# A change to a kernel

A Trainium2 kernel in raw Bass. Each change is traced through the code before it is run; then its result is given, and at the end why.

## The inputs

From the reference program:

~~~python
kernel_name = 'mk_recurrent_d1_jaxref_r4_81f34e'
~~~

The reference program's inputs, by name, type and shape:

~~~text
L0_attn_x: float32 [16, 512, 256]
L0_attn_conv_dw_w: float32 [256, 1, 3]
L0_attn_conv_dw_b: float32 [256]
L0_attn_conv_pw_w: float32 [256, 256]
L0_attn_conv_pw_b: float32 [256]
L0_attn_conv_norm_g: float32 [256]
L0_attn_gru_norm_g: float32 [256]
L0_attn_gru_w: float32 [512, 256]
L0_attn_ff_norm_g: float32 [256]
L0_attn_ff_w1: float32 [1024, 256]
L0_attn_ff_b1: float32 [1024]
L0_attn_ff_w2: float32 [256, 1024]
L0_attn_ff_b2: float32 [256]
L0_ffn_w_gate: float32 [704, 256]
L0_ffn_w_up: float32 [704, 256]
L0_ffn_w_down: float32 [256, 704]
~~~

## The kernel

This version passes the check below. Parts that the changes do not touch are left out, as marked.

~~~python
import concourse.bass as bass
from concourse import mybir
from contextlib import ExitStack
F32 = mybir.dt.float32
F32R = mybir.dt.float32r
BF16 = mybir.dt.bfloat16
I16 = mybir.dt.uint16
ALU = mybir.AluOpType
ACT = mybir.ActivationFunctionType
AX = mybir.AxisListType
P = 128
LN_EPS = 1e-5
NORM_FLOOR_SQ = 1e-24
FP4_BLOCK = 16
FP4_MAX = 6.0
SCALE_FLOOR = 1e-12
ROUND_MAGIC = 1.5 * 2.0 ** 22
NUDGE = 1.0 + 2.0 ** -22
class Steps:
    def __init__(self, sem):
        self.sem, self.base, self.n = sem, 0, 0
    def start(self, base):
        self.base, self.n = base, 0
    def mark(self, instruction):
        self.n += 1
        instruction.then_inc(self.sem, 1)
        return self.base + self.n
def mixed_recurrent_kernel(nc, x, columns, pw_t, gru_t, w1_t, w2_t, w_gate, w_up, w_down, identity, out):
    B, L, D = x.shape
    T = L // P
    KD = D // P
    NF = w1_t.shape[1]
    KF = NF // P
    NI = w_gate.shape[0]
    HALF = NI // 2
    KI = -(-NI // P)
    LAST = NI - (KI - 1) * P
    NBD, NBI = D // FP4_BLOCK, NI // FP4_BLOCK
    NFULL = NI // P
    WT = 2 * NFULL + 1
    assert B % 2 == 0 and 2 * LAST == P and KD == 2 and T == 4
    ctx = ExitStack()
    with ctx:
        def sb(name, shape, dt=F32):
            return ctx.enter_context(nc.sbuf_tensor(name, shape, dt))
        def ps(name, shape, dt=F32):
            return ctx.enter_context(nc.psum_tensor(name, shape, dt))
        def sem(name):
            return ctx.enter_context(nc.semaphore(name))
        ident = sb("ident", [P, P])
# ... lines 51 to 56 left out
        biases = cols[:, KD * 6:KD * 9].rearrange("p (a k) -> p a k", k=KD)
        b1c = cols[:, KD * 9:KD * 9 + KF]
        pw = sb("pw", [P, KD, D])
# ... lines 60 to 66 left out
        dn = sb("dn", [P, KI, D])
        x_in = sb("x_in", [P, T, D])
        x_res = sb("x_res", [P, 2, T, D])
        stats = sb("stats", [P, T, 6])
        moments = sb("moments", [P, T, 2])
        ln_in = sb("ln_in", [P, T])
        rstd = sb("rstd", [P, T])
        rms_t = sb("rms_t", [P, 3, T])
        rms0 = sb("rms0", [P, T])
        xn = sb("xn", [P, T, D])
        xc = sb("xc", [P, T, D])
        xq = sb("xq", [P, T, D])
        xn_t = sb("xn_t", [P, KD, L])
        y = sb("y", [P, KD, L])
        xq_hi = sb("xq_hi", [P, KD, L], F32R)
        xq_lo = sb("xq_lo", [P, KD, L], F32R)
        x1 = sb("x1", [P, KD, L])
        sq = sb("sq", [P, KD, L])
        sqs = sb("sqs", [P, L])
        ss_row = sb("ss_row", [P, T])
# ... lines 87 to 93 left out
        x2 = sb("x2", [P, KD, L])
# ... lines 95 to 114 left out
        gu_ps = ps("gu_ps", [P, 2, 2, 512])
        w_ps = ps("w_ps", [P, 4, 512])
        ld_x = sem("x_loaded")
        xres_ready = sem("xres_ready")
# ... lines 119 to 131 left out
        stats_ready = sem("stats_ready")
        rstd_ready = sem("rstd_ready")
        rms0_ready = sem("rms0_ready")
        xn_ready = sem("xn_ready")
        xc_ready = sem("xc_ready")
        xq_ready = sem("xq_ready")
        xnt_done = sem("xnt_done")
        xct_done = sem("xct_done")
        xqt_done = sem("xqt_done")
        xnt_ready = sem("xnt_ready")
        y0_ready = sem("y0_ready")
        y_ready = sem("y_ready")
        xqhi_ready = sem("xqhi_ready")
        xqlo_ready = sem("xqlo_ready")
        pw_done = sem("pw_done")
        x1_ready = sem("x1_ready")
        sq_ready = sem("sq_ready")
        sqs_ready = sem("sqs_ready")
        ss_done = sem("ss_done")
        ss_ready = sem("ss_ready")
# ... lines 152 to 161 left out
        x2_ready = sem("x2_ready")
# ... lines 163 to 166 left out
        sg_ready = sem("sg_ready")
# ... lines 168 to 180 left out
        x_v = x.rearrange("b (t p) d -> b p t d", p=P)
# ... lines 182 to 184 left out
        def ff1_bank(j):
            return gu_ps[:, 1 - j // 2 % 2, j % 2, :]
# ... lines 187 to 199 left out
        def over_chunks(engine, body):
            body(0, 0, False, True)
            with engine.Fori(0, (B - 2) // 2) as i:
                body(i * 2 + 1, 1, True, True)
                body(i * 2 + 2, 0, True, True)
            return body(B - 1, 1, True, False)
        @block.sync
        def _(sp):
            sp.dma_start(x_in[:], x_v[0]).then_inc(ld_x, 16)
            sp.dma_start(gu_rows[:, 0:NFULL, :],
                         w_gate[0:NFULL * P, :].rearrange("(t p) d -> p t d", p=P)).then_inc(ld_gu, 16)
            sp.dma_start(gu_rows[:, NFULL:2 * NFULL, :],
                         w_up[0:NFULL * P, :].rearrange("(t p) d -> p t d", p=P)).then_inc(ld_gu, 16)
            sp.dma_start(gu_rows[0:LAST, WT - 1, :], w_gate[NFULL * P:NI, :]).then_inc(ld_gu, 16)
            sp.dma_start(gu_rows[LAST:P, WT - 1, :], w_up[NFULL * P:NI, :]).then_inc(ld_gu, 16)
            sp.dma_start(dn_rows, w_down.rearrange("(t p) n -> p t n", p=P)).then_inc(ld_dn, 16)
            sp.dma_start(w1_f, w1_t.rearrange("(t p) n -> p t n", p=P)).then_inc(ld_w1, 16)
            sp.dma_start(w2[:], w2_t.rearrange("(t p) n -> p t n", p=P)).then_inc(ld_w2, 16)
            def load(c):
                sp.wait_ge(xn_ready, c)
                sp.wait_ge(xres_ready, c)
                sp.dma_start(x_in[:], x_v[c]).then_inc(ld_x, 16)
            def store(c):
                sp.wait_ge(out_ready, c + 1)
                sp.dma_start(out_v[c], o[:]).then_inc(stored, 16)
            load(1)
            load(2)
            with sp.Fori(0, B - 3) as i:
                store(i)
                load(i + 3)
            store(B - 3)
            store(B - 2)
            for t in range(T):
                sp.wait_ge(last_ready, t + 1)
                sp.dma_start(out_v[B - 1][:, t, :], o[:, t, :]).then_inc(stored, 16)
            sp.wait_ge(stored, 16 * (B - 1 + T) + 16)
        @block.gpsimd
        def _(pool):
            steps = Steps(pool_step)
            nc.gpsimd.memset(ones[:], 1.0)
            constants = steps.mark(nc.gpsimd.memset(neg_half[:], -0.5))
            nc.gpsimd.memset(hq[:, :, NI:KI * P], 0.0).then_inc(constants_ready, 1)
            pool.wait_ge(pool_step, constants)
            def layernorm_scales(c, base):
                steps.start(base)
                pool.wait_ge(stats_ready, c + 1)
                TT = nc.gpsimd.tensor_tensor
                TT(rstd[:], ln_in[:], neg_half[:], ALU.pow).then_inc(rstd_ready, 1)
                pool.wait_ge(rstd_ready, c + 1)
                n = steps.mark(TT(rms_t[:, 1, :], rms_t[:, 0, :], rstd[:], ALU.mult))
                pool.wait_ge(pool_step, n)
                n = steps.mark(TT(rms_t[:, 2, :], rms_t[:, 1, :], rstd[:], ALU.mult))
                pool.wait_ge(pool_step, n)
                TT(rms0[:], rms_t[:, 2, :], neg_half[:], ALU.pow).then_inc(rms0_ready, 1)
            def rms_scale(n):
                pool.wait_ge(ss_ready, n + 1)
                nc.gpsimd.tensor_tensor(inv_rms[:], ss_row[:], neg_half[:], ALU.pow).then_inc(inv_ready, 1)
            def output_sum(c, parity):
                pool.wait_ge(sg_ready, T * (c + 1))
                pool.wait_ge(xres_ready, c + 1)
                nc.gpsimd.tensor_tensor(o[:], o[:], x_res[:, parity], ALU.add).then_inc(out_ready, 1)
            layernorm_scales(0, 1)
            for j, (_, src, hi, lo) in enumerate(scaled_weights):
                for k in range(KD):
                    pool.wait_ge(whi_ready, KD * j + k + 1)
                    nc.gpsimd.tensor_tensor(lo[:, k, :], src[:, k, :], hi[:, k, :].bitcast(F32),
                                            ALU.subtract).then_inc(wlo_ready, 1)
            def body(c, parity, tail, front):
                rms_scale(c * 2)
                if front:
                    layernorm_scales(c + 1, 1 + (c + 1) * 2)
                rms_scale(c * 2 + 1)
                if tail:
                    output_sum(c - 1, 1 - parity)
            over_chunks(pool, body)
        @block.vector
        def _(dve):
            V = nc.vector
            steps = Steps(dve_step)
            def blocks(ap, nb):
                return ap.rearrange("p (b k) -> p b k", k=FP4_BLOCK)
            def spread(ap, nb):
                return ap.unsqueeze(2).to_broadcast([P, nb, FP4_BLOCK])
            def fp4_scales(src, nb):
                am, scale, wide, inv = q_amax[:, 0:nb], q_scale[:, 0:nb], q_wide[:, 0:nb], q_inv[:, 0:nb]
                s = steps.mark(V.tensor_reduce(am, blocks(src, nb), AX.X, ALU.max, apply_absolute_value=True))
                dve.wait_ge(dve_step, s)
                s = steps.mark(V.tensor_scalar(wide, am, 1.0 / FP4_MAX * NUDGE, SCALE_FLOOR * NUDGE,
                                               ALU.mult, ALU.max))
                V.tensor_scalar(scale, am, 1.0 / FP4_MAX, SCALE_FLOOR, ALU.mult, ALU.max)
                dve.wait_ge(dve_step, s)
                return steps.mark(V.reciprocal(inv, wide))
            def fp4_ratios(src, nb, scales):
                dve.wait_ge(dve_step, scales)
                return steps.mark(V.tensor_tensor(blocks(q_y[:, 0:nb * FP4_BLOCK], nb), blocks(src, nb),
                                                  spread(q_inv[:, 0:nb], nb), ALU.mult))
            def fp4_round(nb, ratios):
                n = nb * FP4_BLOCK
                yv, ev, mv = q_y[:, 0:n], q_e[:, 0:n], q_m[:, 0:n]
                high_half = yv.bitcast(I16).rearrange("p (n h) -> p n h", h=2)[:, :, 1]
                dve.wait_ge(dve_step, ratios)
                s = steps.mark(V.tensor_scalar(ev.bitcast(I16), high_half, 0x7F80, None, ALU.bitwise_and))
                dve.wait_ge(dve_step, s)
                s = steps.mark(V.tensor_scalar(mv, ev, 1.0, ROUND_MAGIC, ALU.max, ALU.mult))
                dve.wait_ge(dve_step, s)
                s = steps.mark(V.tensor_tensor(yv, yv, mv, ALU.add))
                dve.wait_ge(dve_step, s)
                return steps.mark(V.tensor_tensor(yv, yv, mv, ALU.subtract))
            def fp4_values(dst, nb, rounded):
                dve.wait_ge(dve_step, rounded)
                return V.tensor_tensor(blocks(dst, nb), blocks(q_y[:, 0:nb * FP4_BLOCK], nb),
                                       spread(q_scale[:, 0:nb], nb), ALU.mult)
            def quantise(src, dst, nb):
                rounded = fp4_round(nb, fp4_ratios(src, nb, fp4_scales(src, nb)))
                return fp4_values(dst, nb, rounded)
            def front_moments(c):
                dve.wait_ge(ld_x, 16 * (c + 1))
                for t in range(T):
                    last = V.bn_stats(stats[:, t, :], x_in[:, t, :])
                s = steps.mark(last)
                dve.wait_ge(dve_step, s)
                V.memset(carrier[:], 0.0)
                for t in range(T):
                    last = V.bn_aggr(moments[:, t, :], stats[:, t, :])
                s = steps.mark(last)
                dve.wait_ge(dve_step, s)
                var = moments[:, :, 1]
                V.tensor_scalar(ln_in[:], var, 1.0, LN_EPS, ALU.mult, ALU.add)
                V.tensor_scalar(rms_t[:, 0, :], var, float(D), NORM_FLOOR_SQ * LN_EPS, ALU.mult,
                                ALU.max).then_inc(stats_ready, 1)
            def front_rows(c):
                dve.wait_ge(rstd_ready, c + 1)
                dve.wait_ge(xnt_done, KD * c)
                for t in range(T):
                    last = V.tensor_scalar(xn[:, t, :], x_in[:, t, :], moments[:, t, 0:1],
                                           rstd[:, t:t + 1], ALU.subtract, ALU.mult)
                last.then_inc(xn_ready, 1)
                dve.wait_ge(xn_ready, c + 1)
                dve.wait_ge(rms0_ready, c + 1)
                dve.wait_ge(xct_done, KD * c)
                for t in range(T):
                    last = V.tensor_scalar(xc[:, t, :], xn[:, t, :], rms0[:, t:t + 1], float(D) ** 0.5,
                                           ALU.mult, ALU.mult)
                last.then_inc(xc_ready, 1)
            def front_fp4(c):
                dve.wait_ge(xqt_done, KD * c)
                flat = lambda a: a[:].rearrange("p t d -> p (t d)")
                quantise(flat(xn), flat(xq), T * NBD).then_inc(xq_ready, 1)
            def front_taps(c):
                for k in range(KD):
                    dve.wait_ge(y0_ready, KD * c + k + 1)
                    tap = lambda j: w_ps[:, k, 0:L - (2 - j)]
                    s = steps.mark(V.scalar_tensor_tensor(y[:, k, 1:L], tap(1), dww[:, k, 1:2], y[:, k, 1:L],
                                                          ALU.mult, ALU.add))
                    dve.wait_ge(dve_step, s)
                    V.scalar_tensor_tensor(y[:, k, 2:L], tap(0), dww[:, k, 0:1], y[:, k, 2:L],
                                           ALU.mult, ALU.add).then_inc(y_ready, 1)
            def front_fp4_low(c):
                for k in range(KD):
                    dve.wait_ge(xqhi_ready, KD * c + k + 1)
                    V.tensor_tensor(xq_lo[:, k, :], gu_ps[:, 1, k, :], xq_hi[:, k, :].bitcast(F32),
                                    ALU.subtract).then_inc(xqlo_ready, 1)
            def hidden(c, t, h):
                dve.wait_ge(silu_ready, 2 * T * c + 2 * t + h + 1)
                V.tensor_tensor(hid[:, t, h * HALF:(h + 1) * HALF], sl[:, h, :],
                                gu_ps[:, h, 1, 0:HALF], ALU.mult).then_inc(hid_ready, 1)
            def hidden_scales(c, t):
                dve.wait_ge(hid_ready, 2 * T * c + 2 * t + 2)
                return fp4_scales(hid[:, t, :], NBI)
            def hidden_values(c, t, rounded):
                dve.wait_ge(hqt_done, KD + T * c + t - 1)
                fp4_values(hq[:, t % 2, 0:NI], NBI, rounded).then_inc(hq_ready, 1)
            def add_squares(n):
                dve.wait_ge(sq_ready, KD * (n + 1))
                V.tensor_tensor(sqs[:], sq[:, 0, :], sq[:, 1, :], ALU.add).then_inc(sqs_ready, 1)
            def clamp_sums(n, bank):
                dve.wait_ge(ss_done, n + 1)
                V.tensor_scalar(ss_row[:], bank[:, 0:T], 1.0 / D, NORM_FLOOR_SQ / D, ALU.mult,
                                ALU.max).then_inc(ss_ready, 1)
            def scaled(n, src, bank):
                dve.wait_ge(bc_done, n + 1)
                for k in range(KD):
                    V.tensor_tensor(xs[:, k, :], bank, src[:, k, :], ALU.mult).then_inc(xs_ready, 1)
            def scaled_low(n):
                for k in range(KD):
                    dve.wait_ge(xshi_ready, KD * n + k + 1)
                    V.tensor_tensor(xs_lo[:, k, :], xs[:, k, :], xs_hi[:, k, :].bitcast(F32),
                                    ALU.subtract).then_inc(xslo_ready, 1)
            def conv_residual(c):
                for k in range(KD):
                    dve.wait_ge(pw_done, KD * c + k + 1)
                    dve.wait_ge(xnt_ready, KD * c + k + 1)
                    V.scalar_tensor_tensor(x1[:, k, :], w_ps[:, k, :], biases[:, 1, k:k + 1], xn_t[:, k, :],
                                           ALU.add, ALU.add).then_inc(x1_ready, 1)
            def recurrence(c):
                for k in range(KD):
                    dve.wait_ge(sigh_ready, KD * c + k + 1)
                    V.scalar_tensor_tensor(cand[:, k, :], gu_ps[:, k, 1, :], 0.5, cand[:, k, :],
                                           ALU.add, ALU.max).then_inc(cand_ready, 1)
                    dve.wait_ge(cand_ready, KD * c + k + 1)
                    s = steps.mark(V.tensor_tensor(cand[:, k, :], cand[:, k, :], take[:, k, :], ALU.mult))
                    dve.wait_ge(dve_step, s)
                    s = steps.mark(V.tensor_tensor_scan(x2[:, k, :], keep[:, k, :], cand[:, k, :], 0.0,
                                                        ALU.mult, ALU.add))
                    dve.wait_ge(dve_step, s)
                    V.tensor_tensor(x2[:, k, :], x2[:, k, :], x1[:, k, :], ALU.add).then_inc(x2_ready, 1)
            def weight_low(p):
                dve.wait_ge(wqhi_ready, p + 1)
                for (lo, src), (hi, _) in zip(weight_places(p, gu_lo), weight_places(p, gu_hi)):
                    last = V.tensor_tensor(lo, src, hi.bitcast(F32), ALU.subtract)
                last.then_inc(wqlo_ready, 1)
            def output(c, t, bank):
                dve.wait_ge(ff2_done, T * c + t + 1)
                if t == 0:
                    dve.wait_ge(stored, 16 * c + 16)
                V.tensor_tensor(o[:, t, :], bank[:, 0:D], g[:, t, :], ALU.mult).then_inc(sg_ready, 1)
            V.memset(carrier[:], 0.0).then_inc(stored, 16)
            dve.wait_ge(ld_const, 32)
# ... lines 418 to 440 left out
            def down_weight(e):
                dve.wait_ge(wqt_done, NFULL + e)
                quantise(dn_rows[:, e, :], hq[:, e, 0:NI], NBI).then_inc(wq_ready, 1)
            prologue_steps = steps.n
            quant = 8
            chunk_steps = 4 * quant + 2 * KD + (2 + quant) + KD
            first_steps = chunk_steps - quant // 2
            def body(c, parity, tail, front):
                steps.start(prologue_steps + first_steps + (c - 1) * chunk_steps if tail else prologue_steps)
                if tail:
                    hidden_values(c - 1, 1, fp4_round(NBI, steps.base))
                conv_residual(c)
                hidden(c, 0, 0)
                hidden(c, 0, 1)
                if tail:
                    scales = hidden_scales(c - 1, 2)
                hidden(c, 1, 0)
                add_squares(c * 2)
                hidden(c, 1, 1)
                if tail:
                    ratios = fp4_ratios(hid[:, 2, :], NBI, scales)
                else:
                    down_weight(0)
                clamp_sums(c * 2, w_ps[:, 0, :])
# ... lines 465 to 469 left out
                    scales = hidden_scales(c - 1, 3)
                hidden(c, 2, 1)
                if tail:
                    ratios = fp4_ratios(hid[:, 3, :], NBI, scales)
                else:
                    down_weight(1)
                scaled(c * 2, x1, w_ps[:, 1, :])
                if tail:
                    dve.wait_ge(dve_step, ratios)
                hidden(c, 3, 0)
                scaled_low(c * 2)
                if tail:
                    rounded = fp4_round(NBI, ratios)
                hidden(c, 3, 1)
                if tail:
                    hidden_values(c - 1, 3, rounded)
                if front:
                    front_moments(c + 1)
                recurrence(c)
                add_squares(c * 2 + 1)
                if tail:
                    output(c - 1, 0, w_ps[:, 0, :])
                clamp_sums(c * 2 + 1, gu_ps[:, 0, 0, :])
                if front:
                    front_rows(c + 1)
                scales = hidden_scales(c, 0)
                scaled(c * 2 + 1, x2, gu_ps[:, 0, 1, :])
                scaled_low(c * 2 + 1)
                if tail:
                    output(c - 1, 1, w_ps[:, 1, :])
                ratios = fp4_ratios(hid[:, 0, :], NBI, scales)
                hidden_values(c, 0, fp4_round(NBI, ratios))
                if tail:
                    output(c - 1, 2, w_ps[:, 2, :])
                    output(c - 1, 3, w_ps[:, 3, :])
                if front:
                    front_fp4(c + 1)
                    front_taps(c + 1)
                ratios = fp4_ratios(hid[:, 1, :], NBI, hidden_scales(c, 1))
                if front:
                    front_fp4_low(c + 1)
                    assert steps.n == (chunk_steps if tail else first_steps), steps.n
                return ratios
            ratios = over_chunks(dve, body)
# ... lines 514 to 516 left out
                hidden_values(B - 1, t, fp4_round(NBI, ratios))
            for t in range(T):
                dve.wait_ge(g_ready, T * (B - 1) + t + 1)
                output(B - 1, t, gu_ps[:, t // 2, t % 2, :])
                dve.wait_ge(sg_ready, T * (B - 1) + t + 1)
                if t == 0:
                    dve.wait_ge(xres_ready, B)
                V.tensor_tensor(o[:, t, :], o[:, t, :], x_res[:, 1, t, :], ALU.add).then_inc(last_ready, 1)
        @block.scalar
        def _(act):
            A = nc.scalar
            act.dma_start(cols[:], columns).then_inc(ld_const, 16)
            act.dma_start(ident[:], identity).then_inc(ld_const, 16)
            act.dma_start(pw[:], pw_t.rearrange("(t p) n -> p t n", p=P)).then_inc(ld_pw, 16)
            act.dma_start(gru_f, gru_t.rearrange("(t p) n -> p t n", p=P)).then_inc(ld_gru, 16)
            def front_xn(c):
                for k in range(KD):
                    act.wait_ge(xnt_done, KD * c + k + 1)
                    act.wait_ge(x1_ready, KD * c)
                    A.copy(xn_t[:, k, :], w_ps[:, 2 + k, :]).then_inc(xnt_ready, 1)
                for k in range(KD):
                    act.wait_ge(xct_done, KD * c + k + 1)
                    act.wait_ge(pw_done, KD * c)
                    A.activation(y[:, k, :], w_ps[:, k, :], ACT.Identity, bias=biases[:, 0, k:k + 1],
                                 scale=dww[:, k, 2:3]).then_inc(y0_ready, 1)
            def front_xq(c):
                for k in range(KD):
                    act.wait_ge(xqt_done, KD * c + k + 1)
                    act.wait_ge(gu_done, 2 * T * c)
                    A.copy(xq_hi[:, k, :], gu_ps[:, 1, k, :]).then_inc(xqhi_ready, 1)
            def squares(n, ready, c, src):
                for k in range(KD):
                    act.wait_ge(ready, KD * c + k + 1)
                    act.wait_ge(sqs_ready, n)
                    A.activation(sq[:, k, :], src[:, k, :], ACT.Square).then_inc(sq_ready, 1)
            def silu_gate(c, t, halves=(0, 1)):
                for h in halves:
                    n = 2 * T * c + 2 * t + h
                    act.wait_ge(gu_done, n + 1)
                    if not (isinstance(c, int) and n < 2):
                        act.wait_ge(hid_ready, n - 1)
                    A.activation(sl[:, h, :], gu_ps[:, h, 0, 0:HALF], ACT.Silu).then_inc(silu_ready, 1)
            def high_part(n, readers):
                for k in range(KD):
                    act.wait_ge(xs_ready, KD * n + k + 1)
                    act.wait_ge(*readers)
                    A.copy(xs_hi[:, k, :], xs[:, k, :]).then_inc(xshi_ready, 1)
            def hq_columns(c, t):
                act.wait_ge(hqt_done, KD + T * c + t + 1)
                act.wait_ge(dn_done, T * c + t)
                A.copy(hq_t[:], w_ps[:, 2:4, :].rearrange("p b n -> p (b n)")[:, 0:KI * P]
                       .rearrange("p (k n) -> p k n", n=P)).then_inc(hqt_ready, 1)
            def silu_f(c, t, bank=w_ps[:, 2, :]):
                act.wait_ge(dn_done, T * c + t + 1)
                if t == 0:
                    act.wait_ge(sg_ready, T * c)
                A.activation(g[:, t, :], bank[:, 0:D], ACT.Silu).then_inc(g_ready, 1)
            def gate(c, k):
                act.wait_ge(gate_done, KD * c + k + 1)
                act.wait_ge(x2_ready, KD * c)
                A.activation(keep[:, k, :], gu_ps[:, k, 0, :], ACT.Sigmoid, scale=-1.0)
                A.activation(take[:, k, :], gu_ps[:, k, 0, :], ACT.Sigmoid).then_inc(coef_ready, 1)
                act.wait_ge(hidden_done, KD * c + k + 1)
                A.activation(cand[:, k, :], gu_ps[:, k, 1, :], ACT.Sigmoid).then_inc(sigh_ready, 1)
            def biased_residual(c):
                for k in range(KD):
                    act.wait_ge(ff2_done, T * c)
                    A.activation(x2b[:, k, :], x2[:, k, :], ACT.Identity,
                                 bias=biases[:, 2, k:k + 1]).then_inc(x2b_ready, 1)
            def gelus(c, tiles):
                act.wait_ge(ff2_done, T * c)
                for j in tiles:
                    act.wait_ge(ff1_done, KF * c + j + 1)
                    A.activation(act1[:, j, :], ff1_bank(j), ACT.Gelu,
                                 bias=b1c[:, j:j + 1]).then_inc(gelu_ready, 1)
            def keep_x(c, parity):
                act.wait_ge(ld_x, 16 * (c + 1))
                if not (isinstance(c, int) and c < 2):
                    act.wait_ge(out_ready, c - 1)
                A.copy(x_res[:, parity], x_in[:]).then_inc(xres_ready, 1)
            act.wait_ge(ld_const, 32)
            act.wait_ge(small_ready, 1)
            keep_x(0, 0)
            front_xn(0)
            for j, (load, src, _, _) in enumerate(scaled_weights):
                act.wait_ge(load, 16)
                for k in range(KD):
                    A.activation(src[:, k, :], src[:, k, :], ACT.Copy,
                                 scale=gains[:, 1 + j, k:k + 1]).then_inc(wscaled, 1)
            for j, (_, src, hi, _) in enumerate(scaled_weights):
                for k in range(KD):
                    act.wait_ge(wscaled, KD * j + k + 1)
                    A.copy(hi[:, k, :], src[:, k, :]).then_inc(whi_ready, 1)
            front_xq(0)
            for p in range(NFULL + 1):
                act.wait_ge(wqt_done, p + 1)
                for hi, src in weight_places(p, gu_hi):
                    last = A.copy(hi, src)
                last.then_inc(wqhi_ready, 1)
            def down_columns(e):
                act.wait_ge(hqt_done, e + 1)
                A.copy(dn[:, :, e * P:(e + 1) * P],
                       w_ps[:, 2:4, :].rearrange("p b n -> p (b n)")[:, 0:KI * P]
                       .rearrange("p (k n) -> p k n", n=P)).then_inc(dnt_ready, 1)
            def body(c, parity, tail, front):
                silu_gate(c, 0)
                if tail:
                    hq_columns(c - 1, 1)
                squares(c * 2, x1_ready, c, x1)
                silu_gate(c, 1)
                if tail:
                    silu_f(c - 1, 1)
                silu_gate(c, 2)
                if tail:
                    hq_columns(c - 1, 2)
                else:
                    down_columns(0)
                high_part(c * 2, (ff1_done, KF * c))
                silu_gate(c, 3, (0,))
                if tail:
                    silu_f(c - 1, 2)
                else:
                    down_columns(1)
                silu_gate(c, 3, (1,))
                gate(c, 0)
                gate(c, 1)
                if tail:
                    hq_columns(c - 1, 3)
                squares(c * 2 + 1, x2_ready, c, x2)
                if tail:
                    silu_f(c - 1, 3)
                high_part(c * 2 + 1, (hidden_done, KD * (c + 1)))
                biased_residual(c)
                gelus(c, range(KF // 2))
                if front:
                    front_xn(c + 1)
                gelus(c, range(KF // 2, KF))
                hq_columns(c, 0)
                if front:
                    front_xq(c + 1)
                silu_f(c, 0, w_ps[:, 2 if front else 0, :])
                if front:
                    keep_x(c + 1, 1 - parity)
            over_chunks(act, body)
            for t in range(1, T):
# ... lines 662 to 664 left out
        def _(pe):
            M = nc.tensor
            def product(psum, left, right, first, last):
                if isinstance(left, tuple):
                    terms = ((left[0], right[0]), (left[0], right[1]), (left[1], right[0]))
                else:
                    terms = ((left, right),)
                for i, (l, r) in enumerate(terms):
                    done = M.matmul(psum, l, r, start=first and i == 0, stop=last and i == len(terms) - 1)
                return done
            def front_transposes(c, src, ready, k, bank, done):
                pe.wait_ge(ready, c + 1)
                for t in range(T):
                    last = M.transpose(bank[:, t * P:(t + 1) * P], src[:, t, k * P:(k + 1) * P], ident[:])
                last.then_inc(done, 1)
            def front_xc(c):
                for k in range(KD):
                    front_transposes(c, xc, xc_ready, k, w_ps[:, k, :], xct_done)
            def pointwise(c):
                for e in range(KD):
                    pe.wait_ge(y_ready, KD * (c + 1))
                    for k in range(KD):
                        last = product(w_ps[:, e, :], pw[:, k, e * P:(e + 1) * P], y[:, k, :], k == 0, k == KD - 1)
                    last.then_inc(pw_done, 1)
            def gate_up(c, t, h):
                n = 2 * T * c + 2 * t + h
                if t == 0:
                    pe.wait_ge(xqhi_ready, KD * (c + 1))
                    pe.wait_ge(xqlo_ready, KD * (c + 1))
                    pe.wait_ge(gelu_ready, KF * c)
                else:
                    pe.wait_ge(hid_ready, n - 1)
                tok = slice(t * P, (t + 1) * P)
                for u in range(2):
                    cut = slice(u * NI + h * HALF, u * NI + (h + 1) * HALF)
                    for k in range(KD):
                        last = product(gu_ps[:, h, u, 0:HALF], (xq_hi[:, k, tok], xq_lo[:, k, tok]),
                                       (gu_hi[:, k, cut], gu_lo[:, k, cut]), k == 0, k == KD - 1)
                last.then_inc(gu_done, 1)
            def sum_squares(n, bank, free):
                pe.wait_ge(sqs_ready, n + 1)
                pe.wait_ge(*free)
                for t in range(T):
                    last = M.matmul(bank[:, t:t + 1], sqs[:, t * P:(t + 1) * P], ones[:, 0:1],
                                    start=True, stop=True)
                last.then_inc(ss_done, 1)
            def spread_scale(n, bank, free):
                pe.wait_ge(inv_ready, n + 1)
                pe.wait_ge(*free)
                for t in range(T):
                    last = M.transpose(bank[:, t * P:(t + 1) * P], inv_rms[:, t:t + 1].to_broadcast([P, P]),
                                       ident[:])
                last.then_inc(bc_done, 1)
            def hq_transposes(c, t, free):
                pe.wait_ge(hq_ready, T * c + t + 1)
                pe.wait_ge(*free)
                for k in range(KI):
                    last = M.transpose(w_ps[:, 2 + k // 4, k % 4 * P:(k % 4 + 1) * P],
                                       hq[:, t % 2, k * P:(k + 1) * P], ident[:])
                last.then_inc(hqt_done, 1)
            def down(c, t, bank=w_ps[:, 2, :]):
                pe.wait_ge(hqt_ready, T * c + t + 1)
                for k in range(KI):
                    rows = P if k < KI - 1 else LAST
                    last = product(bank[:, 0:D], hq_t[0:rows, k, :], dn[0:rows, k, :], k == 0, k == KI - 1)
                last.then_inc(dn_done, 1)
            def gru(c, k):
                pe.wait_ge(xshi_ready, KD * (2 * c + 1))
                pe.wait_ge(xslo_ready, KD * (2 * c + 1))
                pe.wait_ge(hid_ready, 2 * T * (c + 1) - 1 + k)
                for which, done in ((1, gate_done), (0, hidden_done)):
                    at = which * D + k * P
                    for q in range(KD):
                        last = product(gu_ps[:, k, 1 - which, :],
                                       (gru_hi[:, q, at:at + P], gru_lo[:, q, at:at + P]),
                                       (xs_hi[:, q, :], xs_lo[:, q, :]), q == 0, q == KD - 1)
                    last.then_inc(done, 1)
            def ff1(c, tiles):
                pe.wait_ge(xshi_ready, KD * (2 * c + 2))
                pe.wait_ge(xslo_ready, KD * (2 * c + 2))
                for j in tiles:
                    if j >= 4:
                        pe.wait_ge(gelu_ready, KF * c + j - 3)
                    for q in range(KD):
                        last = product(ff1_bank(j),
                                       (w1_hi[:, q, j * P:(j + 1) * P], w1_lo[:, q, j * P:(j + 1) * P]),
                                       (xs_hi[:, q, :], xs_lo[:, q, :]), q == 0, q == KD - 1)
                    last.then_inc(ff1_done, 1)
            def ff2(c, t, bank, free):
                pe.wait_ge(gelu_ready, KF * (c + 1))
                pe.wait_ge(x2b_ready, KD * (c + 1))
                if free:
                    pe.wait_ge(*free)
                tok = slice(t * P, (t + 1) * P)
                for k in range(KD):
                    M.matmul(bank[:, k * P:(k + 1) * P], x2b[:, k, tok], ident[:], is_transpose=True,
                             start=k == 0, stop=False)
                for j in range(KF):
                    last = product(bank[:, 0:D], act1[:, j, tok], w2[:, j, :], False, j == KF - 1)
                last.then_inc(ff2_done, 1)
            pe.wait_ge(ld_const, 32)
            for k in range(KD):
                front_transposes(0, xn, xn_ready, k, w_ps[:, 2 + k, :], xnt_done)
            front_xc(0)
            for k in range(KD):
                front_transposes(0, xq, xq_ready, k, gu_ps[:, 1, k, :], xqt_done)
            pe.wait_ge(ld_pw, 16)
            pointwise(0)
            for p in range(NFULL + 1):
                tiles = min(2, WT - 2 * p)
                pe.wait_ge(wq_ready, p + 1)
                if p < 2:
                    pe.wait_ge(xnt_ready, KD)
                else:
                    pe.wait_ge(wqlo_ready, p - 1)
                for k in range(KD):
                    for t in range(tiles):
                        at = (2 * k + t) * P
                        last = M.transpose(w_ps[:, 2 + p % 2, at:at + P],
                                           hq[:, p % 2, t * D + k * P:t * D + (k + 1) * P], ident[:])
                last.then_inc(wqt_done, 1)
            pe.wait_ge(wqlo_ready, NFULL + 1)
# ... lines 787 to 790 left out
            def down_weight(e):
                pe.wait_ge(wq_ready, NFULL + 2 + e)
                pe.wait_ge(dnt_ready, e)
                for k in range(KI):
                    last = M.transpose(w_ps[:, 2 + k // 4, k % 4 * P:(k % 4 + 1) * P],
                                       hq[:, e, k * P:(k + 1) * P], ident[:])
                last.then_inc(hqt_done, 1)
            def body(c, parity, tail, front):
                gate_up(c, 0, 0)
                gate_up(c, 0, 1)
                if tail:
                    hq_transposes(c - 1, 1, (g_ready, T * c - 3))
                gate_up(c, 1, 0)
                gate_up(c, 1, 1)
                sum_squares(c * 2, w_ps[:, 0, :], (x1_ready, KD * (c + 1)))
                if tail:
                    down(c - 1, 1)
                gate_up(c, 2, 0)
                gate_up(c, 2, 1)
                spread_scale(c * 2, w_ps[:, 1, :], (x1_ready, KD * (c + 1)))
                if tail:
                    hq_transposes(c - 1, 2, (g_ready, T * c - 2))
                else:
                    down_weight(0)
                gate_up(c, 3, 0)
                if tail:
                    down(c - 1, 2)
                gate_up(c, 3, 1)
                if not tail:
                    down_weight(1)
                gru(c, 0)
                gru(c, 1)
                if tail:
                    hq_transposes(c - 1, 3, (g_ready, T * c - 1))
                    ff2(c - 1, 0, w_ps[:, 0, :], (ss_ready, 2 * c + 1))
                    down(c - 1, 3)
                sum_squares(c * 2 + 1, gu_ps[:, 0, 0, :], (coef_ready, KD * c + 1))
                if tail:
                    ff2(c - 1, 1, w_ps[:, 1, :], (xs_ready, KD * (2 * c + 1)))
                spread_scale(c * 2 + 1, gu_ps[:, 0, 1, :], (cand_ready, KD * c + 1))
                if tail:
                    ff2(c - 1, 2, w_ps[:, 2, :], (g_ready, T * c))
                    ff2(c - 1, 3, w_ps[:, 3, :], (hqt_ready, T * c))
                ff1(c, range(KF // 2))
                if not tail:
                    pe.wait_ge(dnt_ready, KD)
                if front:
                    for k in range(KD):
                        if tail:
                            pe.wait_ge(sg_ready, T * c - 1 + k)
                        front_transposes(c + 1, xn, xn_ready, k, w_ps[:, 2 + k, :], xnt_done)
                    front_xc(c + 1)
                ff1(c, range(KF // 2, KF))
                hq_transposes(c, 0, (xnt_ready, KD * (c + 2)) if front else (sg_ready, T * c))
                if front:
                    pe.wait_ge(gelu_ready, KF * c + KF - 2)
                    for k in range(KD):
                        front_transposes(c + 1, xq, xq_ready, k, gu_ps[:, 1, k, :], xqt_done)
                else:
                    ff2(c, 0, gu_ps[:, 0, 0, :], None)
                down(c, 0, w_ps[:, 2 if front else 0, :])
                if front:
                    pointwise(c + 1)
            over_chunks(pe, body)
            for t in range(1, T):
                hq_transposes(B - 1, t, (hqt_ready, T * (B - 1) + t))
                ff2(B - 1, t, gu_ps[:, t // 2, t % 2, :], None)
                if t >= 2:
                    pe.wait_ge(g_ready, T * (B - 1) + t - 1)
                down(B - 1, t, w_ps[:, t % 2, :])
def kernel(**inputs):
# ... lines 862 to 867 left out
    B, L, D = x.shape
    KD = D // P
    def as_columns(v):
        return v.reshape(-1, P).T
# ... lines 872 to 889 left out
    args = [nc.dram_tensor(n, v.shape, mb.dt.from_np(v.dtype), kind="ExternalInput").ap()
            for n, v in arrays.items()]
    out = nc.dram_tensor("out_dram", x.shape, mb.dt.float32, kind="ExternalOutput").ap()
# ... lines 893 to 896 left out
~~~

## The check

Each version is built for the chip and then run in the instruction-level simulator with its race detector on. The run must end, and the outputs must be finite and agree with the reference within bounds. A version can fail by a data race, a semaphore race, a deadlock, NaN or inf, wrong values, a read of memory that it has not written, or a refusal by the build. The simulator fills memory that was never written with NaN and refuses most reads of bytes that still belong to an earlier tile.

## Change 1, to the kernel above

~~~diff
--- before.py
+++ after.py
@@ -76,7 +76,6 @@
         xn = sb("xn", [P, T, D])
         xc = sb("xc", [P, T, D])
         xq = sb("xq", [P, T, D])
-        xn_t = sb("xn_t", [P, KD, L])
         y = sb("y", [P, KD, L])
         xq_hi = sb("xq_hi", [P, KD, L], F32R)
         xq_lo = sb("xq_lo", [P, KD, L], F32R)
@@ -135,10 +134,8 @@
         xn_ready = sem("xn_ready")
         xc_ready = sem("xc_ready")
         xq_ready = sem("xq_ready")
-        xnt_done = sem("xnt_done")
         xct_done = sem("xct_done")
         xqt_done = sem("xqt_done")
-        xnt_ready = sem("xnt_ready")
         y0_ready = sem("y0_ready")
         y_ready = sem("y_ready")
         xqhi_ready = sem("xqhi_ready")
@@ -217,7 +214,6 @@
             sp.dma_start(w2[:], w2_t.rearrange("(t p) n -> p t n", p=P)).then_inc(ld_w2, 16)
             def load(c):
                 sp.wait_ge(xn_ready, c)
-                sp.wait_ge(xres_ready, c)
                 sp.dma_start(x_in[:], x_v[c]).then_inc(ld_x, 16)
             def store(c):
                 sp.wait_ge(out_ready, c + 1)
@@ -256,7 +252,7 @@
                 nc.gpsimd.tensor_tensor(inv_rms[:], ss_row[:], neg_half[:], ALU.pow).then_inc(inv_ready, 1)
             def output_sum(c, parity):
                 pool.wait_ge(sg_ready, T * (c + 1))
-                pool.wait_ge(xres_ready, c + 1)
+                pool.wait_ge(xres_ready, 16 * (c + 1))
                 nc.gpsimd.tensor_tensor(o[:], o[:], x_res[:, parity], ALU.add).then_inc(out_ready, 1)
             layernorm_scales(0, 1)
             for j, (_, src, hi, lo) in enumerate(scaled_weights):
@@ -325,22 +321,17 @@
                 dve.wait_ge(dve_step, s)
                 var = moments[:, :, 1]
                 V.tensor_scalar(ln_in[:], var, 1.0, LN_EPS, ALU.mult, ALU.add)
-                V.tensor_scalar(rms_t[:, 0, :], var, float(D), NORM_FLOOR_SQ * LN_EPS, ALU.mult,
+                V.tensor_scalar(rms_t[:, 0, :], var, 1.0, NORM_FLOOR_SQ * LN_EPS / D, ALU.mult,
                                 ALU.max).then_inc(stats_ready, 1)
             def front_rows(c):
                 dve.wait_ge(rstd_ready, c + 1)
-                dve.wait_ge(xnt_done, KD * c)
+                dve.wait_ge(pw_done, KD * c)
+                dve.wait_ge(xc_ready, c)
                 for t in range(T):
                     last = V.tensor_scalar(xn[:, t, :], x_in[:, t, :], moments[:, t, 0:1],
                                            rstd[:, t:t + 1], ALU.subtract, ALU.mult)
                 last.then_inc(xn_ready, 1)
                 dve.wait_ge(xn_ready, c + 1)
-                dve.wait_ge(rms0_ready, c + 1)
-                dve.wait_ge(xct_done, KD * c)
-                for t in range(T):
-                    last = V.tensor_scalar(xc[:, t, :], xn[:, t, :], rms0[:, t:t + 1], float(D) ** 0.5,
-                                           ALU.mult, ALU.mult)
-                last.then_inc(xc_ready, 1)
             def front_fp4(c):
                 dve.wait_ge(xqt_done, KD * c)
                 flat = lambda a: a[:].rearrange("p t d -> p (t d)")
@@ -376,8 +367,9 @@
                 dve.wait_ge(ss_done, n + 1)
                 V.tensor_scalar(ss_row[:], bank[:, 0:T], 1.0 / D, NORM_FLOOR_SQ / D, ALU.mult,
                                 ALU.max).then_inc(ss_ready, 1)
-            def scaled(n, src, bank):
+            def scaled(n, src, bank, ready):
                 dve.wait_ge(bc_done, n + 1)
+                dve.wait_ge(*ready)
                 for k in range(KD):
                     V.tensor_tensor(xs[:, k, :], bank, src[:, k, :], ALU.mult).then_inc(xs_ready, 1)
             def scaled_low(n):
@@ -385,12 +377,6 @@
                     dve.wait_ge(xshi_ready, KD * n + k + 1)
                     V.tensor_tensor(xs_lo[:, k, :], xs[:, k, :], xs_hi[:, k, :].bitcast(F32),
                                     ALU.subtract).then_inc(xslo_ready, 1)
-            def conv_residual(c):
-                for k in range(KD):
-                    dve.wait_ge(pw_done, KD * c + k + 1)
-                    dve.wait_ge(xnt_ready, KD * c + k + 1)
-                    V.scalar_tensor_tensor(x1[:, k, :], w_ps[:, k, :], biases[:, 1, k:k + 1], xn_t[:, k, :],
-                                           ALU.add, ALU.add).then_inc(x1_ready, 1)
             def recurrence(c):
                 for k in range(KD):
                     dve.wait_ge(sigh_ready, KD * c + k + 1)
@@ -449,7 +435,6 @@
                 steps.start(prologue_steps + first_steps + (c - 1) * chunk_steps if tail else prologue_steps)
                 if tail:
                     hidden_values(c - 1, 1, fp4_round(NBI, steps.base))
-                conv_residual(c)
                 hidden(c, 0, 0)
                 hidden(c, 0, 1)
                 if tail:
@@ -473,7 +458,7 @@
                     ratios = fp4_ratios(hid[:, 3, :], NBI, scales)
                 else:
                     down_weight(1)
-                scaled(c * 2, x1, w_ps[:, 1, :])
+                scaled(c * 2, x1, w_ps[:, 1, :], (x1_ready, KD * (c + 1)))
                 if tail:
                     dve.wait_ge(dve_step, ratios)
                 hidden(c, 3, 0)
@@ -493,7 +478,7 @@
                 if front:
                     front_rows(c + 1)
                 scales = hidden_scales(c, 0)
-                scaled(c * 2 + 1, x2, gu_ps[:, 0, 1, :])
+                scaled(c * 2 + 1, x2, gu_ps[:, 0, 1, :], (x2_ready, KD * (c + 1)))
                 scaled_low(c * 2 + 1)
                 if tail:
                     output(c - 1, 1, w_ps[:, 1, :])
@@ -520,7 +505,7 @@
                 output(B - 1, t, gu_ps[:, t // 2, t % 2, :])
                 dve.wait_ge(sg_ready, T * (B - 1) + t + 1)
                 if t == 0:
-                    dve.wait_ge(xres_ready, B)
+                    dve.wait_ge(xres_ready, 16 * B)
                 V.tensor_tensor(o[:, t, :], o[:, t, :], x_res[:, 1, t, :], ALU.add).then_inc(last_ready, 1)
         @block.scalar
         def _(act):
@@ -529,11 +514,14 @@
             act.dma_start(ident[:], identity).then_inc(ld_const, 16)
             act.dma_start(pw[:], pw_t.rearrange("(t p) n -> p t n", p=P)).then_inc(ld_pw, 16)
             act.dma_start(gru_f, gru_t.rearrange("(t p) n -> p t n", p=P)).then_inc(ld_gru, 16)
-            def front_xn(c):
-                for k in range(KD):
-                    act.wait_ge(xnt_done, KD * c + k + 1)
-                    act.wait_ge(x1_ready, KD * c)
-                    A.copy(xn_t[:, k, :], w_ps[:, 2 + k, :]).then_inc(xnt_ready, 1)
+            def front_xc(c):
+                act.wait_ge(xn_ready, c + 1)
+                act.wait_ge(rms0_ready, c + 1)
+                act.wait_ge(xct_done, KD * c)
+                for t in range(T):
+                    last = A.activation(xc[:, t, :], xn[:, t, :], ACT.Copy, scale=rms0[:, t:t + 1])
+                last.then_inc(xc_ready, 1)
+            def front_y(c):
                 for k in range(KD):
                     act.wait_ge(xct_done, KD * c + k + 1)
                     act.wait_ge(pw_done, KD * c)
@@ -544,6 +532,18 @@
                     act.wait_ge(xqt_done, KD * c + k + 1)
                     act.wait_ge(gu_done, 2 * T * c)
                     A.copy(xq_hi[:, k, :], gu_ps[:, 1, k, :]).then_inc(xqhi_ready, 1)
+            def conv_residual(c):
+                for k in range(KD):
+                    act.wait_ge(pw_done, KD * c + k + 1)
+                    act.wait_ge(x2_ready, KD * c)
+                    A.activation(x1[:, k, :], w_ps[:, k, :], ACT.Identity,
+                                 bias=biases[:, 1, k:k + 1]).then_inc(x1_ready, 1)
+            def residual_squares(c):
+                for k in range(KD):
+                    act.wait_ge(pw_done, KD * c + k + 1)
+                    act.wait_ge(sqs_ready, 2 * c)
+                    A.activation(sq[:, k, :], w_ps[:, k, :], ACT.Square,
+                                 bias=biases[:, 1, k:k + 1]).then_inc(sq_ready, 1)
             def squares(n, ready, c, src):
                 for k in range(KD):
                     act.wait_ge(ready, KD * c + k + 1)
@@ -590,14 +590,14 @@
                     A.activation(act1[:, j, :], ff1_bank(j), ACT.Gelu,
                                  bias=b1c[:, j:j + 1]).then_inc(gelu_ready, 1)
             def keep_x(c, parity):
-                act.wait_ge(ld_x, 16 * (c + 1))
                 if not (isinstance(c, int) and c < 2):
                     act.wait_ge(out_ready, c - 1)
-                A.copy(x_res[:, parity], x_in[:]).then_inc(xres_ready, 1)
+                act.dma_start(x_res[:, parity], x_v[c]).then_inc(xres_ready, 16)
             act.wait_ge(ld_const, 32)
             act.wait_ge(small_ready, 1)
             keep_x(0, 0)
-            front_xn(0)
+            front_xc(0)
+            front_y(0)
             for j, (load, src, _, _) in enumerate(scaled_weights):
                 act.wait_ge(load, 16)
                 for k in range(KD):
@@ -619,10 +619,11 @@
                        w_ps[:, 2:4, :].rearrange("p b n -> p (b n)")[:, 0:KI * P]
                        .rearrange("p (k n) -> p k n", n=P)).then_inc(dnt_ready, 1)
             def body(c, parity, tail, front):
+                conv_residual(c)
                 silu_gate(c, 0)
                 if tail:
                     hq_columns(c - 1, 1)
-                squares(c * 2, x1_ready, c, x1)
+                residual_squares(c)
                 silu_gate(c, 1)
                 if tail:
                     silu_f(c - 1, 1)
@@ -645,11 +646,13 @@
                 squares(c * 2 + 1, x2_ready, c, x2)
                 if tail:
                     silu_f(c - 1, 3)
+                if front:
+                    front_xc(c + 1)
                 high_part(c * 2 + 1, (hidden_done, KD * (c + 1)))
                 biased_residual(c)
                 gelus(c, range(KF // 2))
                 if front:
-                    front_xn(c + 1)
+                    front_y(c + 1)
                 gelus(c, range(KF // 2, KF))
                 hq_columns(c, 0)
                 if front:
@@ -683,8 +686,11 @@
             def pointwise(c):
                 for e in range(KD):
                     pe.wait_ge(y_ready, KD * (c + 1))
+                    for t in range(T):
+                        M.matmul(w_ps[:, e, t * P:(t + 1) * P], xn[:, t, e * P:(e + 1) * P], ident[:],
+                                 is_transpose=True, start=t == 0, stop=False)
                     for k in range(KD):
-                        last = product(w_ps[:, e, :], pw[:, k, e * P:(e + 1) * P], y[:, k, :], k == 0, k == KD - 1)
+                        last = product(w_ps[:, e, :], pw[:, k, e * P:(e + 1) * P], y[:, k, :], False, k == KD - 1)
                     last.then_inc(pw_done, 1)
             def gate_up(c, t, h):
                 n = 2 * T * c + 2 * t + h
@@ -763,8 +769,6 @@
                     last = product(bank[:, 0:D], act1[:, j, tok], w2[:, j, :], False, j == KF - 1)
                 last.then_inc(ff2_done, 1)
             pe.wait_ge(ld_const, 32)
-            for k in range(KD):
-                front_transposes(0, xn, xn_ready, k, w_ps[:, 2 + k, :], xnt_done)
             front_xc(0)
             for k in range(KD):
                 front_transposes(0, xq, xq_ready, k, gu_ps[:, 1, k, :], xqt_done)
@@ -773,9 +777,7 @@
             for p in range(NFULL + 1):
                 tiles = min(2, WT - 2 * p)
                 pe.wait_ge(wq_ready, p + 1)
-                if p < 2:
-                    pe.wait_ge(xnt_ready, KD)
-                else:
+                if p >= 2:
                     pe.wait_ge(wqlo_ready, p - 1)
                 for k in range(KD):
                     for t in range(tiles):
@@ -835,13 +837,11 @@
                 if not tail:
                     pe.wait_ge(dnt_ready, KD)
                 if front:
-                    for k in range(KD):
-                        if tail:
-                            pe.wait_ge(sg_ready, T * c - 1 + k)
-                        front_transposes(c + 1, xn, xn_ready, k, w_ps[:, 2 + k, :], xnt_done)
+                    if tail:
+                        pe.wait_ge(sg_ready, T * c - 2)
                     front_xc(c + 1)
                 ff1(c, range(KF // 2, KF))
-                hq_transposes(c, 0, (xnt_ready, KD * (c + 2)) if front else (sg_ready, T * c))
+                hq_transposes(c, 0, (sg_ready, T * c))
                 if front:
                     pe.wait_ge(gelu_ready, KF * c + KF - 2)
                     for k in range(KD):
~~~

### Trace

**Step 1. The hunks, in order.**
1. Buffer `xn_t` goes.
2. Semaphores `xnt_done` and `xnt_ready` go.
3. SP `load(c)` drops its wait on `xres_ready`.
4. Pool `output_sum` waits `xres_ready` at `16 * (c + 1)`.
5. `front_moments` computes `rms_t[:, 0]` without D. `front_rows` waits `pw_done` and `xc_ready`, and no longer writes `xc`.
6. `scaled` gains a wait, `x1_ready` or `x2_ready`. DVE `conv_residual` goes.
7. The tail waits `xres_ready, 16 * B`.
8. ACT gains `front_xc`, `front_y`, `conv_residual` and `residual_squares`. `keep_x` becomes a DMA into `x_res`, adding 16 to `xres_ready`.
9. PE `pointwise` transposes `xn` into `w_ps[:, e]` before the products. The `xn` transposes into banks 2 and 3 go, and the waits on `w_ps` change.

**Step 2. Arithmetic of the scale.** Before, rms0 = (D·var·rstd²)^-0.5 and `xc` = `xn`·rms0·sqrt(D). After, rms0 = (var·rstd²)^-0.5 and `xc` = `xn`·rms0. The floor is divided by D, so it agrees too: 1e-29/256 is about 4e-32, a normal fp32. Values are unchanged.

**Step 3. Does `pointwise` accumulate correctly?** For each e, four fp32 transposes fill columns 0–511 of one bank, with `start=t == 0` only on the first. That clears the bank's bits; t = 1..3 find clear bits and overwrite, setting them. The products then run with first `False` and add. The Trainium skill's PSUM page says an fp32 transpose sets the bit, and its exception covers only narrower outputs. Output [d, token] is xnᵀ, matching the old `xn_t` term. The old contents of `w_ps[:, 0:2]` (xcᵀ) were read by ACT `front_y` and DVE `front_taps`; `y_ready >= KD * (c + 1)` follows both.

**Step 4. `xn` and `xc` lifetimes.** `front_rows(c)` overwrites `xn` after `pw_done >= 2c` (PE readers of chunk c-1) and `xc_ready >= c` (ACT reader). The fp4 reader is on DVE itself, with `dve_step` waits. ACT `front_xc(c)` overwrites `xc` after `xct_done >= 2c`. For c = 0 all three are zero; for c = 1 they are 2, 1 and 2, each the total of chunk 0. Could Pool overwrite `rms0` for chunk c+1 while ACT still reads chunk c? Pool needs `stats_ready` from `front_moments(c + 1)`. On DVE that follows `scaled(c * 2, ...)`, whose `x1_ready` wait chains back through `pw_done`, `y0_ready`, `xct_done` and `xc_ready`. It cannot.

**Step 5. `x_in`.** `load(c)` waits only `xn_ready >= c`. The remaining readers are `bn_stats` and the row normalisation, both ahead of that increment, and `keep_x` no longer reads `x_in`. The dropped wait has nothing left to protect.

**Step 6. `x1`, `sq` and the PSUM banks.** ACT writes `x1` after `x2_ready >= 2c`, the last read by `recurrence(c - 1)`. DVE readers get `x1_ready >= 2(c+1)` in `scaled`, before `recurrence`. `residual_squares` rereads `w_ps[:, k]` later. The next writer, `sum_squares(c * 2, w_ps[:, 0, :])`, waits `sqs_ready >= 2c+1`, which needs both `sq_ready` marks, so both banks are read by then. (w+b)² equals x1². A pointer bias on `Identity` or `Square`, and a pointer scale on `Copy`, are ACTIVATE operands.

**Step 7. `w_ps` at the front.** PE writes banks 0 and 1 in `front_xc(c + 1)` after `sg_ready >= 4c-2`, so outputs t = 0 and 1 of chunk c-1 have read them. For c = 0, bank 0 was read before `ss_ready` 1, bank 1 before `xs_ready`, and `gru` waits downstream of both. `hq_transposes(c, 0)` waits `sg_ready >= 4c`, covering banks 2 and 3 after `ff2` t = 2, 3; for c = 0 the preceding `dnt_ready, KD` does it. Prologue weights p = 0, 1 find banks 2 and 3 unused by the removed transposes.

**Step 8. Can the new order block?** In a middle body, ACT `front_xc(c + 1)` waits `xn_ready >= c+2`. DVE reaches that after `output(c - 1, 0)` and `clamp_sums(c * 2 + 1)`, which need `ff2(c - 1, 0)` and squares that ACT has already issued. PE's `down(c - 1, 3)` needs `hq_columns(c - 1, 3)`, also earlier on ACT. `hidden_values(c, 0)` precedes outputs 2 and 3 on DVE, and `front_taps` waits only for `front_y`, whose inputs need outputs 0 and 1. No cycle is found. The removed functions held no `steps.mark`, so the step count stands.

**Step 9. `xres_ready` as a DMA semaphore.** `keep_x(0)` starts at the beginning. `keep_x(1)` starts at the end of `body(0)`, with no wait, since `c < 2`. Does anything wait for DMA 0 to land between them? The printed waiters are `output_sum` and the tail. `output_sum(0)` runs in Pool's `body(1)` and waits for 16; ACT may have issued DMA 1 by then, as nothing makes it follow that wait. So DMA 0 and DMA 1 can both be adding to `xres_ready` when 16 is awaited.

Middle trip: `keep_x(c + 1)` waits `out_ready >= c`, so output_sum(c-1) is done and chunks up to c-1 were counted. DMA c, issued at the end of body c-1, has no waiter until `output_sum(c)`, which waits `16 * (c + 1)`. DMAs c and c+1 share the count again. The wait can be met by, say, 12 increments of DMA c and 4 of DMA c+1, leaving part of `x_res[:, parity]` unlanded.

Does being on one ACT queue order them? The Trainium skill's DMA page says completion is not FIFO per issuing engine, and warns of this very case: two DMAs in flight on one semaphore let a later one's early increments fill the count. By contrast `load` is serialised through `xn_ready`, and `store` through `stored` and `out_ready`. The last wait, `16 * B`, is the full total and is sound.

**Step 10. Limits and weighing.** Parts of `body`, the DVE prologue and the tail are left out; the finding does not rest on them. Buffer reuse of `x_res` is itself ordered by `out_ready`. Values, PSUM and progress all close. What remains is the partial wait on `xres_ready`, which the increments of two unordered DMAs can meet; under it lies a possible stale read of `x_res`. The doubt is whether the detector takes DMAs of one queue as completing in order. The forecast is a semaphore race on `xres_ready`, reported first at Pool's wait in `output_sum`.

Verdict before the run: it fails with a semaphore race (chance of passing: 37 in 100).

### Result

The version failed with a semaphore race.

~~~text
SemaphoreRace: Pool (I-177) waits for semaphore $101 xres_ready >= 16, which can be met by Activation (I-1549) (incremented it to 16) and also by Activation (I-1716) (incremented it to 32): on hardware the wait may pass after either.
~~~

## Trying a fix

Step 9 found this: Pool's I-177 in `output_sum` awaits `xres_ready` at 16, while Activation's I-1549 and I-1716, likely DMAs 0 and 1 of `keep_x`, bring 16 and 32. A repair can land each DMA before the next is issued; `keep_x` covers every trip and waiter.

~~~diff
--- before.py
+++ after.py
@@ -593,4 +593,5 @@
                 if not (isinstance(c, int) and c < 2):
                     act.wait_ge(out_ready, c - 1)
+                act.wait_ge(xres_ready, 16 * c)
                 act.dma_start(x_res[:, parity], x_v[c]).then_inc(xres_ready, 16)
             act.wait_ge(ld_const, 32)
~~~

Before DMA c is issued, exactly 16·c increments exist and all have landed, so DMA c+1 is ordered after every increment that a wait for `16 * (c + 1)` counts. For c = 0 the wait is for zero. No cycle arises, since the awaited DMA was issued earlier and depends on nothing behind it. The remaining risk is a second fault in the reordered `w_ps`, `xn` or `x1` handling that the first report hid. Chance of passing: 86 in 100.

The patched version passed the check.

The pass confirms that ordering each residual load behind its predecessor clears the report and brings no deadlock; the patched version was not run on a chip. The patch cures the fault. It gives up the overlap of two successive loads into `x_res`. One semaphore per parity would be another place to mend, since the `out_ready` wait in `keep_x` already orders loads of one parity. That was not run.

## Why change 1 failed

The rule is on the Trainium skill's DMA page: with two DMAs in flight on one semaphore, the later one's early engine completions can fill the count, and issue order on one engine is not completion order. In the kernel before the change, `A.copy` on ACT made the increments, one per copy.

A chip is exposed too: the awaited count could be reached by mixed increments with part of `x_res` still stale. A whole chunk separates the two issues, so it may be rare.

The trace in hindsight. The forecast was right, and step 9 decided it: `keep_x(1)` "with no wait, since `c < 2`", the threshold `16 * (c + 1)`, and the DMA page's warning. The message confirms the semaphore and the place that step 10 named.

Recounted: in step 9 the `out_ready >= c` of `keep_x(c + 1)`, in step 7 `sg_ready >= 4c-2` as outputs 0 and 1 of chunk c-1, and in step 2 1e-29/256, about 4e-32, all hold.

Step 10's doubt, whether the detector takes one queue's DMAs as completing in order, is settled: it does not. The patched version's pass shows that the failure hid no other that this check finds. The parts left out, named in step 10, carried no weight.

To carry over. When an engine copy whose increments stepped a semaphore by 1 becomes a DMA stepping it by 16, look at each wait for a count below the final total: every later DMA on that semaphore must be ordered after that wait, or after the full counts of the DMAs that the wait counts. The same holds wherever DMAs share a semaphore. A wait for the total of all of them, such as `16 * B`, needs no order between them. A wait on an older chunk's consumer, such as `out_ready >= c` before DMA c+1, leaves DMA c in flight.
